# A change to a kernel

A Trainium2 kernel in raw Bass. Each change is traced through the code before it is run; then its result is given, and at the end why.

## The inputs

From the reference program:

~~~python
kernel_name = 'mk_sandwich_d2_jaxref_r4_e142e5'
~~~

The reference program's inputs, by name, type and shape:

~~~text
L0_attn_x: float32 [4, 1024, 256]
L0_attn_Wq: float32 [256, 256]
L0_attn_Wk: float32 [256, 256]
L0_attn_Wv: float32 [256, 256]
L0_attn_proj: float32 [256, 64]
L0_ffn_gate_w: float32 [8, 256]
L0_ffn_w_gate: float32 [8, 256, 352]
L0_ffn_w_up: float32 [8, 256, 352]
L0_ffn_w_down: float32 [8, 352, 256]
L0_ffn_sw_gate: float32 [256, 704]
L0_ffn_sw_up: float32 [256, 704]
L0_ffn_sw_down: float32 [704, 256]
L1_attn_Wq: float32 [256, 1024]
L1_attn_Wk: float32 [256, 1024]
L1_attn_Wv: float32 [256, 1024]
L1_attn_Wo: float32 [1024, 256]
L1_ffn_ln1_g: float32 [256]
L1_ffn_ln1_b: float32 [256]
L1_ffn_Wqkv: float32 [256, 768]
L1_ffn_Wproj: float32 [256, 256]
L1_ffn_ln2_g: float32 [256]
L1_ffn_ln2_b: float32 [256]
L1_ffn_Wgate: float32 [256, 8]
L1_ffn_W1: float32 [8, 256, 1024]
L1_ffn_b1: float32 [8, 1024]
L1_ffn_W2: float32 [8, 1024, 256]
L1_ffn_b2: float32 [8, 256]
~~~

## The kernel

This version passes the check below. Parts that the changes do not touch are left out, as marked.

~~~python
STOP = 4
from contextlib import ExitStack
import numpy as np
import concourse.bass as bass
from concourse import mybir
F32 = mybir.dt.float32
F32R = mybir.dt.float32r
BF16 = mybir.dt.bfloat16
I32 = mybir.dt.int32
U32 = mybir.dt.uint32
ALU = mybir.AluOpType
ACT = mybir.ActivationFunctionType
AX = mybir.AxisListType
P = 128
B, L, D = 4, 1024, 256
N = B * L
T = N // P
TB = L // P
KD = D // P
# ... lines 20 to 22 left out
E = 8
# ... lines 24 to 36 left out
        self.engine, self.sem, self.n = engine, sem, 0
    def step(self, instruction):
        self.n += 1
        instruction.then_inc(self.sem, 1)
        self.engine.wait_ge(self.sem, self.n)
# ... lines 42 to 55 left out
def norm_phase(nc, tag, x, ident, y=None, ysum=None, x_src=None, residual=True, xn=None, xT_sb=None,
# ... lines 57 to 61 left out
    with ExitStack() as ctx:
# ... lines 63 to 66 left out
        st = sb("st", [P, T, 6])
# ... lines 68 to 70 left out
        ot = sb("ot", [P, 2, KD, 2 * P]) if xT_dram is not None else None
# ... lines 72 to 79 left out
        def _(sp):
            if x_src is not None:
                sp.dma_start(x[:, :, :], tiles_of(x_src)).then_inc(x_in, 16)
            if zero is not None:
                zeros, rows = zero
# ... lines 85 to 174 left out
        def _(act):
# ... lines 176 to 182 left out
            with act.Fori(0, T // 4) as i:
                for u in range(2):
# ... lines 185 to 188 left out
                    if gain is None:
                        dst = ot[:, u, :, :] if xT_dram is not None else xT_sb[:, :, bass.ds(s * 2 * P, 2 * P)]
                        act.activation(dst, tp[u][:, :, :], ACT.Copy).then_inc(moved, 1)
                    else:
                        act.sem_inc(seen, 1)
                        for k in range(KD):
                            m = act.activation(xT_sb[:, k, bass.ds(s * 2 * P, 2 * P)], tp[u][:, k, :], ACT.Identity,
                                               scale=gain[0][:, k:k + 1], bias=gain[1][:, k:k + 1])
# ... lines 197 to 223 left out
def layer0_attention(nc, w, xn, xT, y, ident):
    C = 512
    with ExitStack() as ctx:
# ... lines 227 to 236 left out
        low = sb("low", [P, 2, C])
# ... lines 238 to 243 left out
        turn = [ps(f"turn{i}", [P, 4, P]) for i in range(2)]
        small = ps("small", [P, 512])
        num = [ps(f"num{i}", [P, 512]) for i in range(2)]
        w_in, w_turned, w_ok, pre_ok, low_ok, exp_ok, fm_ok, turn_ok, kt_ok, mid, mid_ok, num_ok, y_ok, ones_ok = (
# ... lines 248 to 302 left out
        def _(dve):
            dve.wait_ge(w_turned, 1)
            dve.tensor_copy(map_w[:, :, 0:PROJ], turn[0][:, 0:2, 0:PROJ])
            dve.tensor_copy(map_w[:, :, PROJ:2 * PROJ], turn[0][:, 2:4, 0:PROJ]).then_inc(w_ok, 1)
            dve.tensor_copy(wvT[:, :, :], turn[1][:, :, :].rearrange("p (k c) n -> p k (c n)", k=KD)).then_inc(w_ok, 1)
            dve.wait_ge(ones_ok, 1)
            with dve.Fori(0, B) as b:
                for c in range(2):
                    dve.wait_ge(pre_ok, b * 2 + c + 1)
                    dve.tensor_scalar(low[:, c, :], pre[c][:, :], 0.0, None, ALU.min).then_inc(low_ok, 1)
# ... lines 313 to 318 left out
                for c in range(2):
                    dve.wait_ge(turn_ok, b * 2 + c + 1)
                    dve.tensor_copy(kt[:, c * 4:c * 4 + 4, :], turn[c][:, :, PROJ:2 * PROJ]).then_inc(kt_ok, 1)
# ... lines 322 to 329 left out
        def _(act):
            act.sem_inc(y_ok, 2)
            with act.Fori(0, B) as b:
                for c in range(2):
                    act.wait_ge(low_ok, b * 2 + c + 1)
                    act.activation(low[:, c, :], low[:, c, :], ACT.Exp).then_inc(exp_ok, 1)
                for t in range(TB):
                    act.wait_ge(num_ok, b * TB + t + 1)
                    act.activation(y[:, b * TB + t, :], num[t % 2][:, 0:D + 1], ACT.Copy).then_inc(y_ok, 1)
# ... lines 339 to 364 left out
def route_phase(nc, tag, gate, gate_is_rows, xT, xn, ident, r, rows, capacity, shared=None):
    C = 512
    FT = (FS + P - 1) // P
    n_chunks = N // C
    with ExitStack() as ctx:
# ... lines 370 to 378 left out
        s, one, two, mask, work, offs = (sb(n, [P, T, E]) for n in ("s", "one", "two", "mask", "work", "offs"))
        rank = sb("rank", [P, T, E])
        col, m1, m2, keep = (sb(n, [P, T]) for n in ("col", "m1", "m2", "keep"))
        before = sb("before", [P, P])
# ... lines 383 to 391 left out
        pt = ps("pt", [P, T, E])
# ... lines 393 to 430 left out
        def shared_act(act, c):
# ... lines 432 to 436 left out
            for h in range(C // P // 2):
                act.wait_ge(down_ok, c * 2 + h + 1)
                act.activation(y[:, bass.ds(c * (C // P) + h * 2, 2), 0:D], pd[:, :, :], ACT.Copy).then_inc(out_ok, 1)
# ... lines 440 to 448 left out
        def _(sp):
# ... lines 450 to 453 left out
            if shared is not None:
                for dst, name in ((wg, "L0_ffn_sw_gate"), (wu, "L0_ffn_sw_up")):
                    sp.dma_start(dst[:, :, 0:FS], sw[name].rearrange("(k p) n -> p k n", p=P)).then_inc(sh_in, 16)
# ... lines 457 to 493 left out
        def _(act):
            for c in range(n_chunks):
# ... lines 496 to 498 left out
                act.activation(logT[:, c % 2, :], pl[0:E, :], ACT.Copy).then_inc(log_ok, 1)
            if shared is not None:
                shared_act(act, 0)
            act.wait_ge(low_ok, 1)
            act.activation(s[:, :, :], s[:, :, :], ACT.Exp).then_inc(exp_ok, 1)
# ... lines 504 to 507 left out
        def _(dve):
# ... lines 509 to 516 left out
            dve.tensor_tensor(s[:, :, :], pt[:, :, :], spread(col[:, :], E), ALU.subtract).then_inc(low_ok, 1)
# ... lines 518 to 534 left out
            dve.tensor_tensor(mask[:, :, :], one[:, :, :], two[:, :, :], ALU.add).then_inc(mask_ok, 1)
# ... lines 536 to 628 left out
def layer0_experts(nc, w, r, rows, outs, ident):
    FT = (F0 + P - 1) // P
    with ExitStack() as ctx:
# ... lines 632 to 649 left out
        py = ps("py", [P, D])
# ... lines 651 to 682 left out
            def step(j, slot, n, m):
                load(j, slot)
                store(j - 1, 1 - slot)
# ... lines 686 to 727 left out
            def step(j, slot, n, m):
                turn_x(j, slot, n)
                up(j, slot)
                down(j - 1, 1 - slot)
            walk(pe, head, step, lambda: down(BLOCKS0 - 1, 1))
        @block.scalar
        def _(act):
            def xT(j, slot):
                act.wait_ge(x_turned, j + 3)
                act.activation(xgT[:, slot, :, :], px[:, :, :], ACT.Copy).then_inc(xT_ok, 1)
# ... lines 738 to 740 left out
            def y(j, slot, n):
                act.wait_ge(y_done, j + 1)
                act.wait_ge(stored[slot], 16 * (n + 1))
                act.activation(yo[:, slot, :], py[:, :], ACT.Copy).then_inc(y_ok, 1)
# ... lines 745 to 747 left out
            def step(j, slot, n, m):
                xT(j, slot)
                silu(j, slot)
                y(j - 1, 1 - slot, m)
            walk(act, head, step, lambda: y(BLOCKS0 - 1, 1, BLOCKS0 // 2 - 1))
        @block.vector
        def _(dve):
            dve.sem_inc(h_ok, 2)
            def hidden(j, slot):
                dve.wait_ge(silu_ok, j + 1)
                dve.tensor_tensor(h[:, slot, :], sg[:, slot, :], pu[slot][:, 0:F0], ALU.mult).then_inc(h_ok, 1)
# ... lines 759 to 763 left out
            def step(j, slot, n, m):
                hiddenT(j - 1, 1 - slot)
                hidden(j, slot)
            walk(dve, lambda: hidden(0, 0), step, lambda: hiddenT(BLOCKS0 - 1, 1))
def combine_phase(nc, tag, r, outs, y, base_rows=None):
    R, fetched = FETCHES, r["fetched"]
    with ExitStack() as ctx:
# ... lines 771 to 783 left out
        def _(dve):
            with dve.Fori(0, T // R) as g:
                for u in range(R):
                    t = g * R + u
                    for i in range(2):
                        dve.wait_ge(fetched[u][i], 16 * (g + 1))
                        dve.scalar_tensor_tensor(out=y[:, t, 0:D], in0=got[:, u, i, :],
                                                 scalar=r["weight"][i][:, bass.ds(t, 1)], in1=y[:, t, 0:D],
                                                 op0=ALU.mult, op1=ALU.add).then_inc(added, 1)
# ... lines 793 to 801 stand in the diff
    n_pairs = B * pairs
    scale = dh ** -0.5
    n_prep = 4
    n_v = 2 if wide else 0
    n_ot = 2 if wide else 0
    n_out = 4 if wide else 0
    n_max = len(MAX_UNITS)
    NARROW = 64
    with ExitStack() as ctx:
# ... lines 811 to 814 left out
        if wide:
            xb = sb("xb", [P, 2, KD, L])
            wqk = sb("wqk", [P, 2, 3, KD, P])
            wo = sb("wo", [P, pairs, D])
            q1, q2, k1, k2 = ([[sb(f"{n}_{s}{c}", [P, L], F32R) for c in range(2)] for s in range(2)]
                              for n in ("q1", "q2", "k1", "k2"))
            o = sb("o", [P, TB, 2 * dh])
            oT = sb("oT", [P, L])
        else:
            qT, kT = ([sb(f"{n}_{s}", [P, L], F32R) for s in range(2)] for n in ("qT", "kT"))
            qc, kc = (sb(n, [P, TB, 2, NARROW]) for n in ("qc", "kc"))
            hi = sb("hi", [P, 2, TB, 2 * dh], F32R)
        v = [sb(f"v{s}", [P, TB, 2, dh + 1]) for s in range(2)]
        pt = [sb(f"pt{c}", [P, PT_AT[TB]]) for c in range(2)]
# ... lines 829 to 836 left out
        g = [ctx.enter_context(nc.psum_tensor(f"{tag}_g{i}", [P, SPAN], F32)) for i in range(2)]
        stp = [ctx.enter_context(nc.psum_tensor(f"{tag}_st{i}", [P, L], F32)) for i in range(2)]
        po = [ctx.enter_context(nc.psum_tensor(f"{tag}_po{i}", [P, 4, P], F32)) for i in range(2)]
        (consts, prep, hi_ok, prep_ok, dup_ok, v_mm, v_ok, mx, max_ok, m_ok, mt_mm, mt_ok, st, pt_ok, pv, o_ok,
         ot_mm, ot_ok, out_mm, out_ok, chain, low_ok, rec_ok) = (sem(n) for n in (
             "consts", "prep", "hi_ok", "prep_ok", "dup_ok", "v_mm", "v_ok", "mx", "max_ok", "m_ok", "mt_mm", "mt_ok",
             "st", "pt_ok", "pv", "o_ok", "ot_mm", "ot_ok", "out_mm", "out_ok", "chain", "low_ok", "rec_ok"))
        passed, chain_pool = sem("passed"), sem("chain_pool")
        wo_in = sem("wo_in")
        loaded = [sem(f"loaded{s}") for s in range(2)]
        rows_out = [sem(f"rows_out{c}") for c in range(2)]
        rows_in = [sem(f"rows_in{c}") for c in range(2)]
# ... lines 849 to 868 stand in the diff
                return [(k1[s][c], q1[s][c], slice(0, P)), (k2[s][c], q2[s][c], slice(0, dh + 2))]
            return [(kT[s], qT[s], head_rows(c, 3 * dh + 2))]
        @block.sync
        def _(sp):
            def load(i, s):
                b, p = i // pairs, i % pairs
                sp.dma_start(xb[:, s, :, :], xT_dram[:, :, bass.ds(b * L, L)]).then_inc(loaded[s], 16)
                for n, name in enumerate(("L1_attn_Wq", "L1_attn_Wk", "L1_attn_Wv")):
                    sp.dma_start(wqk[:, s, n, :, :],
                                 w[name].rearrange("(k p) n -> p k n", p=P)[:, :, bass.ds(p * P, P)])\
                      .then_inc(loaded[s], 16)
            def step(i, s, nxt, more):
                if wide and more:
                    sp.wait_ge(v_mm, n_v * (i + 1))
                    load(i + 2, s)
                if nxt:
                    for c in range(2):
                        sp.wait_ge(mt_ok, 2 * (i + 1) + c + 1)
                        dst = q2[1 - s][c][dh:dh + 2, :] if wide else qT[1 - s][NARROW * c + 3 * dh:
                                                                              NARROW * c + 3 * dh + 2, :]
                        sp.dma_start(m_dram[c].rearrange("h (t q) -> (h t) q", q=P), mt[:, c, :].bitcast(F32))\
                          .then_inc(rows_out[c], 16)
                        sp.wait_ge(rows_out[c], 16 * (i + 2))
                        sp.dma_start(dst.bitcast(F32), m_dram[c]).then_inc(rows_in[c], 16)
# ... lines 893 to 898 left out
            with sp.Fori(0, (n_pairs - 4) // 2) as j:
                step(j * 2 + 1, 1, True, True)
                step(j * 2 + 2, 0, True, True)
            step(n_pairs - 3, 1, True, True)
            step(n_pairs - 2, 0, True, False)
        @block.tensor
        def _(pe):
            fills = []
            def fill(i, i_of, reader, per_pair, index):
                n = len(fills)
                if n >= 2:
                    sem_, per, off, at = fills[-2]
                    pe.wait_ge(sem_, (i + off) * per + at + 1)
                fills.append((reader, per_pair, i_of, index))
# ... lines 913 to 952 stand in the diff
                diagonal = z == (tile + 1) * P
                m = pe.matmul(bank[:, 0:z - a], q_[rows, tile * P:(tile + 1) * P], k_[rows, a:z],
                              start=True, stop=not diagonal)
                if diagonal:
# ... lines 957 to 970 stand in the diff
                    for n, (k_, q_, rows) in enumerate(score_passes(s, c)):
                        last = n == len(score_passes(s, c)) - 1 and a != k * P
                        m = pe.matmul(stp[k % 2][:, a:z], k_[rows, k * P:(k + 1) * P], q_[rows, a:z],
                                      start=(n == 0), stop=last)
                    if a == k * P:
                        m = pe.matmul(stp[k % 2][:, a:a + P], ident16[:, :], lateT[:, :], start=False, stop=True)
                m.then_inc(st, 1)
            def weigh(i, s, c, k):
                pe.wait_ge(pt_ok, 2 * TB * i + c * TB + k + 3)
                if k == 0:
                    pe.wait_ge(o_ok, 2 * i + c)
                    if c == 0:
                        pe.wait_ge(v_ok, (n_v or 1) * (i + 1))
                for t in range(k, TB):
                    at = PT_AT[k] + (t - k) * P
                    m = pe.matmul(po[t // 4][:, t % 4, 0:dh + 1], pt[c][:, at:at + P], v[s][:, k, c, :],
# ... lines 987 to 1000 stand in the diff
                bank = fill(i, -1, out_ok, n_out, u)
                for h in range(2):
                    t = u * 2 + h
# ... lines 1004 to 1036 stand in the diff
                pe.wait_ge(wo_in, 16)
            walk(pe, step)
# ... lines 1039 to 1108 stand in the diff
                    src = q_src[:, bass.ds(b * TB, TB), bass.ds(n * D + p * 2 * dh, 2 * dh)]
                    dve.tensor_scalar(hi[:, n, :, :], src, scale if n == 0 else 1.0, None, ALU.mult).then_inc(hi_ok, 1)
                dve.wait_ge(hi_ok, 2 * (i + 2))
                for n in range(2):
                    for c in range(2):
                        src = q_src[:, bass.ds(b * TB, TB), bass.ds(n * D + p * 2 * dh + c * dh, dh)]
                        dst = (qc[:, :, c, dh:2 * dh], kc[:, :, c, 2 * dh:3 * dh])[n]
                        dve.scalar_tensor_tensor(out=dst, in0=src, scalar=scale if n == 0 else 1.0,
                                                 in1=hi[:, n, :, c * dh:(c + 1) * dh].bitcast(F32),
                                                 op0=ALU.mult, op1=ALU.subtract).then_inc(low_ok, 1)
            def max_unit(i, c, u, bank):
                tile, a, z = MAX_UNITS[u]
                dve.wait_ge(mx, 2 * n_max * (i + 1) + c * n_max + u + 1)
                dve.tensor_reduce(parts[c][:, tile, a // SPAN:a // SPAN + 1], bank[:, 0:z - a], AX.X, ALU.max)\
                   .then_inc(max_ok, 1)
            def minus_max(i, c):
                dve.wait_ge(max_ok, 2 * n_max * (i + 1) + (c + 1) * n_max)
                dve.tensor_reduce(neg[:, :], parts[c][:, :, :], AX.X, ALU.max, negate=True).then_inc(chain, 1)
                dve.wait_ge(chain, 2 * (2 * (i + 1) + c) + 1)
                dve.tensor_copy(mm[:, c, 0, :], neg[:, :]).then_inc(chain, 1)
                dve.wait_ge(chain, 2 * (2 * (i + 1) + c) + 2)
# ... lines 1130 to 1136 stand in the diff
                for h in range(2):
                    r = dve.reciprocal(rec[:, 4 * h:4 * h + 4], po[h][:, :, dh])
                r.then_inc(rec_ok, 1)
                dve.wait_ge(rec_ok, 2 * i + c + 1)
                if wide and c == 0:
                    dve.wait_ge(ot_mm, n_ot * i)
                for h in range(2):
                    if wide:
                        dst = o[:, 4 * h:4 * h + 4, c * dh:(c + 1) * dh]
                    else:
                        b, p = i // pairs, i % pairs
                        dst = q_src[:, bass.ds(b * TB + 4 * h, 4), bass.ds(p * 2 * dh + c * dh, dh)]
                    m = dve.tensor_tensor(dst, po[h][:, :, 0:dh], spread(rec[:, 4 * h:4 * h + 4], dh), ALU.mult)
                m.then_inc(o_ok, 1)
            def add_out(i, u, bank):
                dve.wait_ge(out_mm, n_out * (i - 1) + u + 1)
                b = (i - 1) // pairs
# ... lines 1154 to 1190 stand in the diff
        def _(pool):
            link = Chain(pool, chain_pool).step
            for c in range(2):
                link(pool.memset(parts[c][:, :, 1:2], MASKED))
            for s in range(2):
                if wide:
                    for c in range(2):
                        link(pool.memset(k2[s][c][dh:dh + 2, :].bitcast(F32), 1.0))
                link(pool.memset(v[s][:, :, :, dh:dh + 1], 1.0))
            if not wide:
                link(pool.memset(qc[:, :, :, :], 0.0))
                link(pool.memset(kc[:, :, :, :], 0.0))
                link(pool.memset(kc[:, :, :, 3 * dh:3 * dh + 2], 1.0))
# ... lines 1204 to 1206 left out
            pool.affine_select(out=late[:, :], in_=late[:, :], compare_op=ALU.is_ge, fill=MASKED, base=0,
                               pattern=[[-1, P]], channel_multiplier=1).then_inc(consts, 1)
            pool.affine_select(out=lateT[:, :], in_=lateT[:, :], compare_op=ALU.is_ge, fill=MASKED, base=0,
                               pattern=[[1, P]], channel_multiplier=-1).then_inc(consts, 1)
            pool.wait_ge(consts, 2)
            def copies(i, s):
                for n in range(2):
                    pool.wait_ge(hi_ok, n_prep * (i + 1) + 2 * n + 2)
                    pool.sem_inc(passed, 1)
                    for c in range(2):
                        rows, other = slice(c * dh, (c + 1) * dh), slice((1 - c) * dh, (2 - c) * dh)
                        if n == 0:
                            m = pool.tensor_copy(q2[s][c][0:dh, :], q1[s][c][rows, :].bitcast(F32))
                        else:
                            m = pool.tensor_copy(k1[s][c][other, :], k1[s][c][rows, :].bitcast(F32))
# ... lines 1222 to 1229 stand in the diff
                    for at in places:
# ... lines 1231 to 1244 stand in the diff
    with ExitStack() as ctx:
        def sb(name, shape, dt=F32):
            return ctx.enter_context(nc.sbuf_tensor(f"qkv_{name}", shape, dt))
        def sem(name):
            return ctx.enter_context(nc.semaphore(f"qkv_{name}"))
        half = HD // 2
        heads = 2 * H1
        raw = sb("raw", [P, KD, G])
        wt = sb("wt", [P, KD, G])
        cos, sin = (sb(n, [P, TB, half]) for n in ("cos", "sin"))
# ... lines 1255 to 1258 left out
        w_in, w_ok, staged, done, rotated, v_ok, prod_ok, seen = (
            sem(n) for n in ("w_in", "w_ok", "staged", "done", "rotated", "v_ok", "prod_ok", "seen"))
        block = ctx.enter_context(nc.Block())
        @block.sync
        def _(sp):
            sp.dma_start(raw[:, :, :], w["L1_ffn_Wqkv"].rearrange("(k p) n -> p k n", p=P)).then_inc(w_in, 16)
            for dst, src in ((cos, tables[0]), (sin, tables[1])):
                sp.dma_start(dst[:, :, :], tiles_of(src)).then_inc(w_in, 16)
# ... lines 1267 to 1275 left out
        def _(act):
            act.sem_inc(v_ok, 2)
            def copy_in(t, u):
                act.wait_ge(done, t + 1)
                act.activation(stage[:, u % 2, :, :], hT[:, :, bass.ds(t * P, P)], ACT.Copy).then_inc(staged, 1)
            with act.Fori(0, T // TB) as b:
                for u in range(TB):
# ... lines 1283 to 1285 left out
                    act.activation(qkv[:, t, 2 * D:G], pb[u % 2][:, :], ACT.Copy).then_inc(v_ok, 1)
        @block.tensor
        def _(pe):
            pe.sem_inc(done, 2)
            pe.wait_ge(w_ok, 6)
            with pe.Fori(0, T // TB) as b:
                for u in range(TB):
                    t = b * TB + u
                    pe.wait_ge(staged, t + 1)
                    pe.wait_ge(v_ok, t + 1)
# ... lines 1296 to 1320 left out
def output_phase(nc, w, ident, o, y):
    with ExitStack() as ctx:
# ... lines 1323 to 1326 left out
        oT = ctx.enter_context(nc.sbuf_tensor("op_oT", [P, 2, 4, P], F32))
        pt = [ctx.enter_context(nc.psum_tensor(f"op_pt{i}", [P, 4, P], F32)) for i in range(2)]
        py = [ctx.enter_context(nc.psum_tensor(f"op_py{i}", [P, 2, D], F32)) for i in range(2)]
# ... lines 1330 to 1363 left out
        def _(act):
            with act.Fori(0, T // 4) as i:
                for u in range(2):
                    s = i * 2 + u
                    act.wait_ge(turned, s + 3)
                    act.activation(oT[:, u, :, :], pt[u][:, :, :], ACT.Copy).then_inc(oT_ok, 1)
        @block.vector
        def _(dve):
            dve.sem_inc(added, 2)
            with dve.Fori(0, T // 4) as i:
                for u in range(2):
                    s = i * 2 + u
                    dve.wait_ge(done, s + 1)
                    rows = y[:, bass.ds(s * 2, 2), :]
                    dve.tensor_tensor(rows, py[u][:, :, :], rows, ALU.add).then_inc(added, 1)
def layer1_experts(nc, w, gain, rows, outs, ident):
# ... lines 1380 to 1382 left out
    with ExitStack() as ctx:
# ... lines 1384 to 1400 left out
        py = [ps(f"py{i}", [P, 2, D]) for i in range(2)]
# ... lines 1402 to 1410 left out
        def _(sp):
# ... lines 1412 to 1417 left out
            def load_x(q, s):
                sp.dma_start(xg[:, s, :, :], x_rows[:, bass.ds(q * (SPAN // P), SPAN // P), :]).then_inc(x_in[s], 16)
# ... lines 1420 to 1428 left out
            def step(q, v, e, more_x, more_w):
                if more_x:
                    sp.wait_ge(x_turned, q + 1)
                    load_x(q + 2, v % 2)
                store(q)
                if v % PER == PER - 1 and more_w:
                    load_w(e + 2, v // PER)
# ... lines 1436 to 1471 left out
            def step(q, v, j, more):
                ws = v // PER
                if v % PER == 0:
                    pe.wait_ge(w_in[ws], 48 * (j + 1))
                up(q, v % 2, ws)
                if more:
                    turn_x(q + 1, (v + 1) % 2, j * 2 + (v + 1) // 2)
                down(q, ws)
# ... lines 1480 to 1492 left out
            def step(q, v, j, more):
                for f in range(FT):
                    act.wait_ge(up_ok, q * FT + f + 1)
                    act.sem_inc(seen, 1)
                    act.activation(hid[:, f, :], ph[f % 2][:, :], ACT.Gelu,
                                   bias=b1[:, bass.ds(j * 2 + v // PER, 1), f:f + 1].rearrange("p o f -> p (o f)"))\
                       .then_inc(hid_ok, 1)
                if more:
                    scale_x(q + 1, (v + 1) % 2)
# ... lines 1502 to 1509 left out
            def step(q, v, j, more):
                for h in range(2):
                    dve.wait_ge(y_done, 2 * q + h + 1)
                    dve.wait_ge(stored[h], 16 * (q + 1))
                    dve.tensor_tensor(yo[:, h, :, :], py[h][:, :, :],
                                      b2[:, v // PER, :].unsqueeze(1).broadcast_to([P, 2, D]), ALU.add).then_inc(y_ok, 1)
# ... lines 1516 to 1522 left out
def load_gains(nc, ctx, w, ident):
    names = ("ln1_g", "ln1_b", "ln2_g", "ln2_b")
    cols = ctx.enter_context(nc.sbuf_tensor("gain_cols", [P, len(names) * KD], F32))
    with ExitStack() as inner:
        rows = inner.enter_context(nc.sbuf_tensor("gain_rows", [len(names) * KD, P], F32))
        turned = inner.enter_context(nc.psum_tensor("gain_turned", [P, len(names) * KD], F32))
        loaded, turned_ok = (inner.enter_context(nc.semaphore(f"gain_{n}")) for n in ("loaded", "turned_ok"))
        block = inner.enter_context(nc.Block())
        @block.sync
        def _(sp):
            for i, name in enumerate(names):
                sp.dma_start(rows[i * KD:(i + 1) * KD, :], w["L1_ffn_" + name].rearrange("(k p) -> k p", p=P))\
                  .then_inc(loaded, 16)
        @block.tensor
        def _(pe):
            pe.wait_ge(loaded, 16 * len(names))
            pe.transpose(turned[:, :], rows[:, :], ident[0:len(names) * KD, 0:len(names) * KD]).then_inc(turned_ok, 1)
# ... lines 1540 to 1545 left out
def build(nc, w, tables, out):
    with ExitStack() as ctx:
        def sb(name, shape, dt=F32):
            return ctx.enter_context(nc.sbuf_tensor(name, shape, dt))
        ident, zeros = sb("ident", [P, P]), sb("zeros", [P, D])
        flat = w["L0_attn_x"].rearrange("b l d -> (b l) d")
        result = out.rearrange("b l d -> (b l) d")
        rows = nc.dram_tensor("sorted_rows", (ROWS0, D), F32).ap()
# ... lines 1554 to 1558 left out
        xT_dram = nc.dram_tensor("xT", (P, KD, N), F32).ap()
# ... lines 1560 to 1633 left out
~~~

## The check

Each version is built for the chip and then run in the instruction-level simulator with its race detector on. The run must end, and the outputs must be finite and agree with the reference within bounds. A version can fail by a data race, a semaphore race, a deadlock, NaN or inf, wrong values, a read of memory that it has not written, or a refusal by the build. The simulator fills memory that was never written with NaN and refuses most reads of bytes that still belong to an earlier tile. The race detector takes semaphore waits and drains, with what follows from them, as order. Queue order serves between TensorE's matmuls and transposes, except in the row-tile case below; on another engine it does not order a compute instruction's write after an earlier compute instruction's read, whatever the distance. It also counts as data races, when nothing orders them, two engines on one PSUM bank and 32-partition quadrant, reads included; two matmuls from different row tiles of one tiling mode into one bank and quadrant; and two Pool instructions in which different Q7 cores both read or both write the same 16 partitions, the cores being counted from each operand's start partition. A wait on an engine's compute instruction covers its earlier compute instructions. Most reads of SBUF or PSUM bytes last written under another tensor's name are refused, padding included.

## Change 1, to the kernel above

~~~diff
--- before.py
+++ after.py
@@ -793,9 +793,52 @@
                         dve.wait_ge(added, 2 * t + i + 1)
 SPAN = 512
 MAX_UNITS = [(q, a, min(a + SPAN, (q + 1) * P)) for q in range(TB) for a in range(0, (q + 1) * P, SPAN)]
-MAX_SHARE = [0, 1, 2, 2, 2, 2, 2, 1]
 PT_AT = [sum(L - P * j for j in range(k)) for k in range(TB + 1)]
 MASKED = -1e30
+def attention_order(wide, cur, prev, nxt, bank):
+    n_max = len(MAX_UNITS)
+    beside = {(c, k): [] for c in range(2) for k in range(TB)}
+    if cur:
+        beside[0, 0].append(("turn", 1, 0))
+    if prev and wide:
+        for h in range(2):
+            beside[1, 2 + h].append(("ot", 0, h))
+        for u in range(4):
+            beside[1, 4 + u].append(("out", 0, u))
+    if nxt:
+        for u in range(4):
+            beside[0, u if wide else u // 2].append(("prep", 0, u))
+        if wide:
+            places = [(0, k) for k in (4, 5, 6, 7)] + [(1, k) for k in range(TB)]
+            places = [q for q in places for _ in range(2)]
+            for h in range(2):
+                beside[1, h].append(("v", 0, h))
+        else:
+            places = [(0, k) for k in range(2, TB) for _ in range(2)]
+            places += [(1, k) for k, n in enumerate((1, 1, 2, 2, 2, 2, 1, 1)) for _ in range(n)]
+        for m, at in enumerate(places):
+            beside[at].append(("max", m // n_max, m % n_max))
+        beside[1, 3 if wide else 1].append(("turn", 0, 0))
+    order = []
+    for c in range(2):
+        for k in range(TB):
+            main = []
+            if cur:
+                main.append(("score", c, k))
+            if c == 0 and prev or c == 1 and cur:
+                main.append(("weigh", 1 - c, k))
+            extra = beside[c, k]
+            mixed = []
+            for m in main:
+                mixed += extra[:1] + [m]
+                extra = extra[1:]
+            for name, a, n in mixed + extra:
+                if name in ("score", "weigh"):
+                    order.append((name, a, n, None))
+                else:
+                    order.append((name, a, n, bank))
+                    bank = 1 - bank
+    return order, bank
 def attention_phase(nc, tag, wide, ident, q_src, out_cols, w=None, xT_dram=None, y=None):
     dh = DK if wide else HD
     pairs = (HA if wide else H1) // 2
@@ -849,20 +892,25 @@
         m_dram = [nc.dram_tensor(f"{tag}_m{c}", (2, L), F32).ap() for c in range(2)]
         block = ctx.enter_context(nc.Block())
         def walk(engine, step):
-            step(-1, 1, False, False, True)
-            step(0, 0, True, False, True)
-            with engine.Fori(0, (n_pairs - 2) // 2) as j:
-                step(j * 2 + 1, 1, True, True, True)
-                step(j * 2 + 2, 0, True, True, True)
-            step(n_pairs - 1, 1, True, True, False)
-            step(n_pairs, 0, False, True, False)
-        def shares(k):
-            return range(sum(MAX_SHARE[:k]), sum(MAX_SHARE[:k + 1]))
+            bank = 0
+            def one(i, s, cur, prev, nxt, nxt2):
+                nonlocal bank
+                order, bank = attention_order(wide, cur, prev, nxt, bank)
+                step(i, s, order, nxt, nxt2)
+            one(-1, 1, False, False, True, True)
+            one(0, 0, True, False, True, True)
+            with engine.Fori(0, (n_pairs - 4) // 2) as j:
+                one(j * 2 + 1, 1, True, True, True, True)
+                one(j * 2 + 2, 0, True, True, True, True)
+            one(n_pairs - 3, 1, True, True, True, True)
+            one(n_pairs - 2, 0, True, True, True, False)
+            one(n_pairs - 1, 1, True, True, False, False)
+            one(n_pairs, 0, False, True, False, False)
         def head_rows(c, n):
             return slice(NARROW * c, NARROW * c + n)
         def max_operands(s, c):
             if wide:
-                return q1[s][c], k1[s][c], slice(0, P)
+                return q1[s][c], k1[s][c], slice(c * dh, (c + 1) * dh)
             return qT[s], kT[s], head_rows(c, dh)
         def score_passes(s, c):
             if wide:
@@ -913,40 +961,35 @@
                 return g[n % 2]
             def shift():
                 fills[:] = [(a, b_, off - 1, d) for a, b_, off, d in fills]
-            def project(i, s):
+            def project(i, s, u):
+                n, h = u // 2, u % 2
+                if u == 0:
+                    if wide:
+                        pe.wait_ge(loaded[s], 64 * ((i + 1) // 2 + 1))
+                    else:
+                        pe.wait_ge(low_ok, 4 * (i + 2))
+                        pe.wait_ge(dup_ok, 4 * (i + 2))
+                bank = fill(i, 1, prep_ok, n_prep, u)
                 if wide:
-                    pe.wait_ge(loaded[s], 64 * ((i + 1) // 2 + 1))
-                if not wide:
-                    pe.wait_ge(low_ok, 4 * (i + 2))
-                    pe.wait_ge(dup_ok, 4 * (i + 2))
-                for n in range(2):
-                    for h in range(2):
-                        u = n * 2 + h
-                        bank = fill(i, 1, prep_ok, n_prep, u)
-                        if wide:
-                            for k in range(KD):
-                                m = pe.matmul(bank[:, :], wqk[:, s, n, k, :], xb[:, s, k, h * SPAN:(h + 1) * SPAN],
-                                              start=(k == 0), stop=(k == KD - 1))
-                        else:
-                            for t in range(4):
-                                m = pe.transpose(bank[:, t * P:(t + 1) * P],
-                                                 (qc, kc)[n][:, h * 4 + t, :, :].rearrange("p c n -> p (c n)"),
-                                                 ident[:, :])
-                        m.then_inc(prep, 1)
-            def project_v(i, s):
-                for h in range(n_v):
-                    bank = fill(i, 1, v_ok, n_v, h)
+                    for k in range(KD):
+                        m = pe.matmul(bank[:, :], wqk[:, s, n, k, :], xb[:, s, k, h * SPAN:(h + 1) * SPAN],
+                                      start=(k == 0), stop=(k == KD - 1))
+                else:
                     for t in range(4):
-                        for k in range(KD):
-                            m = pe.matmul(bank[:, t * P:(t + 1) * P],
-                                          xb[:, s, k, (h * 4 + t) * P:(h * 4 + t + 1) * P], wqk[:, s, 2, k, :],
-                                          start=(k == 0), stop=(k == KD - 1))
-                    m.then_inc(v_mm, 1)
+                        m = pe.transpose(bank[:, t * P:(t + 1) * P],
+                                         (qc, kc)[n][:, h * 4 + t, :, :].rearrange("p c n -> p (c n)"), ident[:, :])
+                m.then_inc(prep, 1)
+            def project_v(i, s, h):
+                bank = fill(i, 1, v_ok, n_v, h)
+                for t in range(4):
+                    for k in range(KD):
+                        m = pe.matmul(bank[:, t * P:(t + 1) * P],
+                                      xb[:, s, k, (h * 4 + t) * P:(h * 4 + t + 1) * P], wqk[:, s, 2, k, :],
+                                      start=(k == 0), stop=(k == KD - 1))
+                m.then_inc(v_mm, 1)
             def max_unit(i, s, c, u):
                 if u == 0 and c == 0:
-                    if wide:
-                        pe.wait_ge(dup_ok, 4 * (i + 2))
-                    pe.wait_ge(prep_ok, n_prep * (i + 2))
+                    pe.wait_ge(hi_ok if wide else prep_ok, n_prep * (i + 2))
                 tile, a, z = MAX_UNITS[u]
                 bank = fill(i, 1, max_ok, 2 * n_max, c * n_max + u)
                 q_, k_, rows = max_operands(s, c)
@@ -957,14 +1000,17 @@
                     m = pe.matmul(bank[:, z - a - P:z - a], ident16[:, :], late[:, :], start=False, stop=True)
                 m.then_inc(mx, 1)
             def turn_max(i, c):
-                pe.wait_ge(m_ok, 2 * (i + 1) + c + 1)
-                bank = fill(i, 1, mt_ok, 2, c)
+                pe.wait_ge(m_ok, 2 * (i + 1 - c) + c + 1)
+                bank = fill(i, 1 - c, mt_ok, 2, c)
                 pe.transpose(bank[0:2 * TB, 0:P], mm[:, c, :, :].rearrange("p h t -> p (h t)").bitcast(F32),
                              ident[:, :]).then_inc(mt_mm, 1)
             def score(i, s, c, k):
                 pe.wait_ge(pt_ok, 2 * TB * i + c * TB + k + 1)
                 if k == 0:
                     pe.wait_ge(rows_in[c], 16 * (i + 1))
+                    if wide and c == 0:
+                        pe.wait_ge(dup_ok, 4 * (i + 1))
+                        pe.wait_ge(prep_ok, n_prep * (i + 1))
                 spans = [(a, z) for a, z in ((0, SPAN), (SPAN, L)) if z > k * P]
                 for a, z in spans:
                     a = max(a, k * P)
@@ -987,14 +1033,13 @@
                                   start=(k == 0 and t % 4 == 0), stop=(t == k), skip_group_check=True)
                 if k == TB - 1:
                     m.then_inc(pv, 1)
-            def turn_o(i):
-                for h in range(n_ot):
-                    if h == 0:
-                        pe.wait_ge(o_ok, 2 * i)
-                    bank = fill(i, -1, ot_ok, n_ot, h)
-                    for t in range(4):
-                        m = pe.transpose(bank[:, t * P:(t + 1) * P], o[:, h * 4 + t, :], ident[:, :])
-                    m.then_inc(ot_mm, 1)
+            def turn_o(i, h):
+                if h == 0:
+                    pe.wait_ge(o_ok, 2 * i)
+                bank = fill(i, -1, ot_ok, n_ot, h)
+                for t in range(4):
+                    m = pe.transpose(bank[:, t * P:(t + 1) * P], o[:, h * 4 + t, :], ident[:, :])
+                m.then_inc(ot_mm, 1)
             def project_o(i, u):
                 if u == 0:
                     pe.wait_ge(ot_ok, n_ot * i)
@@ -1004,33 +1049,24 @@
                     m = pe.matmul(bank[:, h * D:(h + 1) * D], oT[:, t * P:(t + 1) * P], wo[:, (i - 1) % pairs, :],
                                   start=True, stop=True)
                 m.then_inc(out_mm, 1)
-            def step(i, s, cur, prev, nxt):
-                if nxt:
-                    project(i, 1 - s)
-                for k in range(TB):
-                    if cur:
-                        score(i, s, 0, k)
-                    if prev:
-                        weigh(i - 1, 1 - s, 1, k)
-                    if nxt:
-                        for u in shares(k):
-                            max_unit(i, 1 - s, 0, u)
-                if nxt:
-                    project_v(i, 1 - s)
-                    turn_max(i, 0)
-                if prev:
-                    turn_o(i)
-                for k in range(TB):
-                    if cur:
-                        score(i, s, 1, k)
-                        weigh(i, s, 0, k)
-                    if prev and 2 <= k < 2 + n_out:
-                        project_o(i, k - 2)
-                    if nxt:
-                        for u in shares(k):
-                            max_unit(i, 1 - s, 1, u)
-                if nxt:
-                    turn_max(i, 1)
+            def step(i, s, order, nxt, nxt2):
+                for name, c, n, _ in order:
+                    if name == "score":
+                        score(i, s, c, n)
+                    elif name == "weigh":
+                        weigh(i - c, s if c == 0 else 1 - s, c, n)
+                    elif name == "prep":
+                        project(i, 1 - s, n)
+                    elif name == "v":
+                        project_v(i, 1 - s, n)
+                    elif name == "max":
+                        max_unit(i, 1 - s, c, n)
+                    elif name == "turn":
+                        turn_max(i, c)
+                    elif name == "ot":
+                        turn_o(i, n)
+                    else:
+                        project_o(i, n)
                 shift()
             pe.wait_ge(consts, 2)
             if wide:
@@ -1039,70 +1075,58 @@
         @block.scalar
         def _(act):
             act.sem_inc(pt_ok, 2)
-            def high(i, s):
-                for n in range(2):
-                    for h in range(2):
-                        u = n * 2 + h
-                        at = slice(h * SPAN, (h + 1) * SPAN)
-                        act.wait_ge(prep, n_prep * (i + 1) + u + 1)
-                        if wide:
-                            for c in range(2):
-                                rows = slice(c * dh, (c + 1) * dh)
-                                m = act.activation((q1, k1)[n][s][c][rows, at], g[u % 2][rows, :], ACT.Copy,
-                                                   scale=scale if n == 0 else 1.0)
-                            m.then_inc(hi_ok, 1)
-                        else:
-                            act.activation((qT, kT)[n][s][:, at], g[u % 2][:, :], ACT.Copy).then_inc(prep_ok, 1)
-            def values(i, s):
-                for h in range(n_v):
-                    act.wait_ge(v_mm, n_v * (i + 1) + h + 1)
+            def high(i, s, u, bank):
+                n, h = u // 2, u % 2
+                at = slice(h * SPAN, (h + 1) * SPAN)
+                act.wait_ge(prep, n_prep * (i + 1) + u + 1)
+                if wide:
                     for c in range(2):
-                        m = act.activation(v[s][:, h * 4:h * 4 + 4, c, 0:dh],
-                                           g[h % 2][:, :].rearrange("p (t c n) -> p t c n", t=4, c=2)[:, :, c, :],
-                                           ACT.Copy)
-                    m.then_inc(v_ok, 1)
-            def exps(i, c):
-                for k in range(TB):
-                    act.wait_ge(st, 2 * TB * i + c * TB + k + 1)
-                    act.activation(pt[c][:, PT_AT[k]:PT_AT[k + 1]], stp[k % 2][:, k * P:L], ACT.Exp)\
-                       .then_inc(pt_ok, 1)
-            def outT(i, nxt):
-                for h in range(n_ot):
-                    act.wait_ge(ot_mm, n_ot * (i - 1) + h + 1)
-                    n = (n_prep + n_max + n_v + 1 if nxt else 0) + h
-                    act.activation(oT[:, h * SPAN:(h + 1) * SPAN], g[n % 2][:, :], ACT.Copy).then_inc(ot_ok, 1)
-            def step(i, s, cur, prev, nxt):
-                if nxt:
-                    high(i, 1 - s)
-                if cur:
-                    exps(i, 0)
-                if nxt:
-                    values(i, 1 - s)
-                if prev:
-                    outT(i, nxt)
-                if cur:
-                    exps(i, 1)
+                        rows = slice(c * dh, (c + 1) * dh)
+                        m = act.activation((q1, k1)[n][s][c][rows, at], bank[rows, :], ACT.Copy,
+                                           scale=scale if n == 0 else 1.0)
+                    m.then_inc(hi_ok, 1)
+                else:
+                    act.activation((qT, kT)[n][s][:, at], bank[:, :], ACT.Copy).then_inc(prep_ok, 1)
+            def values(i, s, h, bank):
+                act.wait_ge(v_mm, n_v * (i + 1) + h + 1)
+                for c in range(2):
+                    m = act.activation(v[s][:, h * 4:h * 4 + 4, c, 0:dh],
+                                       bank[:, :].rearrange("p (t c n) -> p t c n", t=4, c=2)[:, :, c, :], ACT.Copy)
+                m.then_inc(v_ok, 1)
+            def exp(i, c, k):
+                act.wait_ge(st, 2 * TB * i + c * TB + k + 1)
+                act.activation(pt[c][:, PT_AT[k]:PT_AT[k + 1]], stp[k % 2][:, k * P:L], ACT.Exp).then_inc(pt_ok, 1)
+            def outT(i, h, bank):
+                act.wait_ge(ot_mm, n_ot * (i - 1) + h + 1)
+                act.activation(oT[:, h * SPAN:(h + 1) * SPAN], bank[:, :], ACT.Copy).then_inc(ot_ok, 1)
+            def step(i, s, order, nxt, nxt2):
+                for name, c, n, bank in order:
+                    if name == "prep":
+                        high(i, 1 - s, n, g[bank])
+                    elif name == "score":
+                        exp(i, c, n)
+                    elif name == "v":
+                        values(i, 1 - s, n, g[bank])
+                    elif name == "ot":
+                        outT(i, n, g[bank])
             walk(act, step)
         @block.vector
         def _(dve):
-            def low(i, s):
-                for n in range(2):
-                    for h in range(2):
-                        u = n * 2 + h
-                        at = slice(h * SPAN, (h + 1) * SPAN)
-                        dve.wait_ge(hi_ok, n_prep * (i + 1) + u + 1)
-                        for c in range(2):
-                            rows = slice(c * dh, (c + 1) * dh)
-                            if n == 0:
-                                dst = q1[s][c][(1 - c) * dh:(2 - c) * dh, at]
-                            else:
-                                dst = k2[s][c][0:dh, at]
-                            m = dve.scalar_tensor_tensor(out=dst, in0=g[u % 2][rows, :],
-                                                         scalar=scale if n == 0 else 1.0,
-                                                         in1=(q1, k1)[n][s][c][rows, at].bitcast(F32),
-                                                         op0=ALU.mult, op1=ALU.subtract)
-                        m.then_inc(prep_ok, 1)
-            def stack(i, s):
+            def low(i, s, u, bank):
+                n, h = u // 2, u % 2
+                at = slice(h * SPAN, (h + 1) * SPAN)
+                dve.wait_ge(hi_ok, n_prep * (i + 1) + u + 1)
+                for c in range(2):
+                    rows = slice(c * dh, (c + 1) * dh)
+                    if n == 0:
+                        dst = q1[s][c][(1 - c) * dh:(2 - c) * dh, at]
+                    else:
+                        dst = k2[s][c][0:dh, at]
+                    m = dve.scalar_tensor_tensor(out=dst, in0=bank[rows, :], scalar=scale if n == 0 else 1.0,
+                                                 in1=(q1, k1)[n][s][c][rows, at].bitcast(F32),
+                                                 op0=ALU.mult, op1=ALU.subtract)
+                m.then_inc(prep_ok, 1)
+            def stack(i):
                 b, p = (i + 1) // pairs, (i + 1) % pairs
                 dve.wait_ge(prep, n_prep * (i + 1))
                 for n in range(2):
@@ -1130,7 +1154,7 @@
                 dve.tensor_tensor(mm[:, c, 1, :], neg[:, :], mm[:, c, 0, :].bitcast(F32), ALU.subtract)\
                    .then_inc(m_ok, 1)
             def max_rows(i, c, bank):
-                dve.wait_ge(mt_mm, 2 * (i + 1) + c + 1)
+                dve.wait_ge(mt_mm, 2 * (i + 1 - c) + c + 1)
                 dve.tensor_copy(mt[:, c, :], bank[0:2 * TB, 0:P]).then_inc(mt_ok, 1)
             def normalise(i, s, c):
                 dve.wait_ge(pv, 2 * i + c + 1)
@@ -1154,37 +1178,24 @@
                 rows = y[:, bass.ds(b * TB + u * 2, 2), :]
                 dve.tensor_tensor(rows, bank[:, :].rearrange("p (t d) -> p t d", t=2), rows, ALU.add)\
                    .then_inc(out_ok, 1)
-            def step(i, s, cur, prev, nxt):
-                n = 0
-                if nxt:
-                    (low if wide else stack)(i, 1 - s)
-                    n += n_prep
-                    for u in range(n_max):
-                        max_unit(i, 0, u, g[(n + u) % 2])
-                    n += n_max
-                    minus_max(i, 0)
-                if prev:
-                    normalise(i - 1, 1 - s, 1)
-                if nxt:
-                    n += n_v
-                    max_rows(i, 0, g[n % 2])
-                    n += 1
-                if prev:
-                    n += n_ot
-                for k in range(TB):
-                    if prev and 2 <= k < 2 + n_out:
-                        add_out(i, k - 2, g[n % 2])
-                        n += 1
-                    if nxt:
-                        for u in shares(k):
-                            max_unit(i, 1, u, g[n % 2])
-                            n += 1
-                if nxt:
-                    minus_max(i, 1)
-                if cur:
-                    normalise(i, s, 0)
-                if nxt:
-                    max_rows(i, 1, g[n % 2])
+            def step(i, s, order, nxt, nxt2):
+                for name, c, n, bank in order:
+                    if name == "prep" and wide:
+                        low(i, 1 - s, n, g[bank])
+                    elif name == "max":
+                        max_unit(i, c, n, g[bank])
+                        if n == n_max - 1:
+                            minus_max(i, c)
+                        if n == 2 and c == 0 and nxt2 and not wide:
+                            stack(i + 1)
+                    elif name == "turn":
+                        max_rows(i, c, g[bank])
+                    elif name == "out":
+                        add_out(i, n, g[bank])
+                    elif name == "weigh" and n == TB - 1:
+                        normalise(i - c, s if c == 0 else 1 - s, c)
+            if not wide:
+                stack(-1)
             dve.wait_ge(consts, 2)
             walk(dve, step)
         @block.gpsimd
@@ -1222,8 +1233,7 @@
                         m.then_inc(dup_ok, 1)
                         pool.wait_ge(dup_ok, 4 * (i + 1) + 2 * n + c + 1)
                         pool.sem_inc(passed, 1)
-            def stack_high(i, s):
-                b, p = (i + 1) // pairs, (i + 1) % pairs
+            def stack_high(i):
                 pool.wait_ge(hi_ok, 2 * (i + 2))
                 pool.sem_inc(passed, 1)
                 for n, places in ((0, (0, 2)), (1, (0, 1))):
@@ -1231,14 +1241,22 @@
                         pool.tensor_copy((qc, kc)[n][:, :, :, at * dh:(at + 1) * dh],
                                          hi[:, n, :, :].bitcast(F32).rearrange("p t (c n) -> p t c n", c=2))\
                             .then_inc(dup_ok, 1)
+            def copy_v(i, s):
+                b, p = (i + 1) // pairs, (i + 1) % pairs
                 pool.wait_ge(pv, 2 * i if not isinstance(i, int) or i >= 0 else 0)
                 pool.sem_inc(passed, 1)
                 pool.tensor_copy(v[s][:, :, :, 0:dh],
                                  q_src[:, bass.ds(b * TB, TB), bass.ds(2 * D + p * 2 * dh, 2 * dh)]
                                  .rearrange("p t (c n) -> p t c n", c=2)).then_inc(v_ok, 1)
-            def step(i, s, cur, prev, nxt):
-                if nxt:
-                    (copies if wide else stack_high)(i, 1 - s)
+            def step(i, s, order, nxt, nxt2):
+                if wide and nxt:
+                    copies(i, 1 - s)
+                if not wide and nxt2:
+                    stack_high(i + 1)
+                if not wide and nxt:
+                    copy_v(i, 1 - s)
+            if not wide:
+                stack_high(-1)
             walk(pool, step)
 def qkv_phase(nc, w, tables, hT, qkv):
     G = 3 * D
~~~

### Trace

1. The diff, hunk by hunk.
- `MAX_SHARE` goes. `attention_order` makes one list per step of score, weigh, prep, v, max, turn, ot and out, with the `g` bank for each fill.
- `walk` carries `bank` and adds `nxt2`; its loop has `(n_pairs - 4) // 2` trips.
- `max_operands` (wide) reads rows `c * dh` to `(c + 1) * dh` of `q1`, `k1`.
- PE: `project`, `project_v`, `turn_o` are split per unit. The wide max waits on `hi_ok`; the wide score waits on `dup_ok` and `prep_ok`. Turn 1 moves to the next step.
- ACT: `high`, `values`, `exp`, `outT` per unit.
- DVE: `low` per unit, and `stack` (`hi`, `qc`, `kc`) runs one pair ahead, with `stack(-1)` before the walk.
- Pool: `stack_high` one pair ahead, with `stack_high(-1)` before the walk, and `copy_v` separate.

2. Are all maximum units placed? `MAX_UNITS` has one unit for each q of 0..3 and two for each q of 4..7, so `n_max` = 12 and 24 are needed. Wide places: (4 + 8) * 2 = 24. Narrow: 6 * 2 + (1+1+2+2+2+2+1+1) = 24. In wide, c=0's last unit is at (1,1) and turn 0 at (1,3). In narrow, c=0's last is at (0,7) and turn 0 at (1,1). Each turn follows its maxima.

3. Does the bank parity hold across `Fori`? A full wide step fills turn 1 + ot 2 + out 4 + prep 4 + v 2 + max 24 + turn 1 = 38. A full narrow step fills 1 + 4 + 24 + 1 = 30. Both are even. Steps -1 and 0 in wide fill 31 and 32, so every trip begins on bank 1. PE uses `g[n % 2]` with n = `len(fills)`, and ACT and DVE get the same parity from the list. It closes.

4. Are the trips right? The walk takes -1, 0, then 1..n_pairs-4, then n_pairs-3, -2, -1 and n_pairs. Slots alternate 1,0,1,0. `nxt2` is false from n_pairs-2 on, where pair i+2 = n_pairs does not exist. It closes.

5. Does the delayed turn count correctly? In step 0, `turn_max(0, 1)` waits on `m_ok` >= 2 * (0 + 1 - 1) + 1 + 1 = 2. Pair 0 supplied two increments in step -1. `max_rows(0, 1, bank)` waits on `mt_mm` >= 2, and SP waits on `mt_ok` >= 2 in its step -1. `score(0, 0, 1, 0)` waits on `rows_in[1]` >= 16, while turn 1 sits earlier, at (0,0), so no cycle forms there. For a middle i = 5 the wait is `m_ok` >= 12, again that pair's second increment. Rewriting `mt[:, 1]` follows a PE transpose issued after the score that waited on `rows_in[1]`, so the previous DMA read is over.

6. Can the narrower wide maximum read something unwritten? Rows `c * dh` hold ACT's high part in both operands, and `pe.wait_ge(hi_ok if wide else prep_ok, n_prep * (i + 2))` covers all four units. DVE's low part and Pool's copy write the other 64 partitions. The maximum is slightly approximate, but numerator and denominator are shifted alike. The full operands are needed by score, which now waits on `dup_ok` >= 4 * (i + 1) and `prep_ok` >= n_prep * (i + 1). The row-tile change between c=0 and c=1 reuses a bank only after `fill` waited on the reader of two fills back. It closes.

7. Is there a wait cycle around `o`? At (0,7) of step i DVE runs `normalise(i - 1, ..., 1)`; PE's ot at (1,2) waits on `o_ok` >= 2i, which that supplies. `normalise(i, s, 0)` waits on `ot_mm` >= 2i, supplied by (1,3), earlier in the order. Out units from (1,4) wait on `ot_ok` >= 2i from ACT. No cycle.

8. Narrow stacking inside the walk: in step i DVE runs `stack(i + 1)` after max unit 2. It waits on `prep` >= 4 * (i + 2), pair i+1's transposes, issued at (0,0) and (0,1). Those transposes waited on `low_ok` and `dup_ok` >= 4 * (i + 2), so the earlier readers of `hi` are finished too. Pool's `stack_high(i + 1)` waits on `hi_ok` >= 2 * (i + 3), which `stack(i + 1)` meets. Ordered.

9. The stacking before the walk. Pool begins the narrow block with
`link(pool.memset(qc[:, :, :, :], 0.0))`, `link(pool.memset(kc[:, :, :, :], 0.0))` and `link(pool.memset(kc[:, :, :, 3 * dh:3 * dh + 2], 1.0))`, and only later increments `consts`. DVE now runs
`if not wide: stack(-1)` and after it `dve.wait_ge(consts, 2)`.
Does anything inside `stack(-1)` order it after the memsets? With i = -1, `dve.wait_ge(prep, n_prep * (i + 1))` is a wait for 0 and holds at once. DVE writes `hi[:, 0]` and `hi[:, 1]`, each incrementing `hi_ok`. `dve.wait_ge(hi_ok, 2 * (i + 2))` waits for 2, which are DVE's own increments. Next come the `scalar_tensor_tensor` writes to `qc[:, :, c, dh:2 * dh]` and `kc[:, :, c, 2 * dh:3 * dh]`. No wait involves Pool.

10. Could another chain give the order? The memsets are linked on `chain_pool`, which `stack` never waits on. The printed DVE body begins with function definitions and goes straight to `stack(-1)`. Before the change, the first stack call came from `walk`, below the `consts` wait; the move takes it above. The Trainium skill states that engines have separate instruction streams and meet only through semaphores. The memset of `qc` covers the very bytes DVE writes, so these are two unordered writes by two engines. If the memset lands late it also zeroes pair 0's low parts.

11. Is Pool's own early call affected? `stack_high(-1)` comes after `pool.wait_ge(consts, 2)`, and its two affine selects follow the linked memsets. Those copies are ordered. `copy_v(-1, 0)` writes `v[0][..., 0:dh]`, after the linked memset of its last column. Only DVE's side is open.

12. Weighing: the schedule, banks, turn counts and wide path close. The one fault is in the narrow phase's prologue, where DVE's `stack(-1)` writes `qc` and `kc` with no order against Pool's memsets. The missing edge exists on every schedule, so the race detector is expected to report it on those bytes before any value is compared.

Verdict before the run: it fails with a data race (chance of passing: 4 in 100).

### Result

The version failed with a data race.

~~~text
RaceCondition: Single-core race (core 0)
WRITE(a2_qc) without proper synchronization with prior op WRITE(a2_qc) which is DVE instruction #3065, but this WRITE is only synchronized with DVE instructions through #3062.
Prior Instruction I-10325 : DVE TensorScalarPtr wait:S[a2_hi_ok]>=2 out=[dt.float32@a2_qc_set+16:[[1024, 128], [128, 8], [1, 16]]] in=[dt.float32@qkv_set:[[24576, 128], [768, 8], [1, 16]], 0.25, dt.float32@a2_hi_set:[[512, 128], [32, 8], [1, 16]]] op0=AluOpType.mult reverse0=False op1=AluOpType.subtract reverse1=False apply_transpose=False is_tensor_scalar_addr=False is_scalar_tensor_tensor=True is_tensor_tensor_scan=False negate_second_output=False  update:S[a2_low_ok]++1
Current Instruction I-11191 :  PL Memset wait:S[a2_chain_pool]>=4 out=[dt.float32@a2_qc_set:[[1024, 128], [1, 1024]]] mode=Const constant=0  update:S[a2_chain_pool]++1
~~~

## Trying a fix

Steps 9 and 10 found this fault: `a2_qc` is written by the DVE TensorScalarPtr I-10325 of `stack(-1)`, which waits only for `a2_hi_ok` >= 2, and by the Pool Memset I-11191. The repair must put `dve.wait_ge(consts, 2)` above that call.

~~~diff
--- before.py
+++ after.py
@@ -1195,7 +1195,7 @@
                     elif name == "weigh" and n == TB - 1:
                         normalise(i - c, s if c == 0 else 1 - s, c)
+            dve.wait_ge(consts, 2)
             if not wide:
                 stack(-1)
-            dve.wait_ge(consts, 2)
             walk(dve, step)
         @block.gpsimd
~~~

Pool increments `consts` only after its linked memsets of `qc` and `kc`, so both are ordered before DVE's writes. No cycle arises: Pool waits for `hi_ok` only in `stack_high(-1)`, after it has issued both `consts` increments. No count changes and stacking still runs one pair ahead. The remaining risk is a second fault hidden in the reordered narrow phase or in left-out lines; the waits recounted there close, so a pass is likely. Chance of passing: 88 in 100.

The patched version passed the check.

The run confirms the moved `consts` wait. The patched version was not run on a chip. It is a cure: DVE's writes to `qc` and `kc` now follow Pool's memsets on any schedule, and `stack` still runs one pair ahead. Given up is the overlap of the first `hi` writes with Pool's set-up. In the forecast, "only in `stack_high(-1)`" is false: Pool's `copies` and the later `stack_high(i + 1)` wait on `hi_ok` too, also below `consts`. Its "must" is too strong as well: a wait on `consts` inside `stack(-1)`, between the `hi` writes and the first write to `qc`, would also order the writes to `qc` and `kc`.

## Why change 1 failed

The rule comes from the stated check: overlapping writes by two engines need an order that follows from semaphore waits or drains, and a wait that an engine's own increments satisfy gives none to the other engine. In the kernel before the change, `stack` ran only inside `walk`, below the `consts` wait, which protected these lines.

A chip is exposed too. The skill's architecture page says engines run in parallel and synchronize only through semaphores. How often the memset would land late was not run.

The trace in hindsight. Steps 9 and 10 decided it, and step 11 rightly cleared Pool's own early call. Recounts agree on 24 maximum units, 38 wide and 30 narrow fills per full step, and threshold 12 for i = 5. Step 6 does not treat the `ident16` mask matmul, which uses all rows of `ident16`, in the same bank as the narrower maximum matmul. The patched version keeps that code and passes in the simulator, as it does with the banks, turn counts and wait chains of steps 2 to 8. The race on `kc` has the same missing edge, but the message names only `qc`; the moved wait stands before both writes.

To carry over. When work is hoisted from a loop into a prologue, check that it is still ordered after another engine's initialisation of the same buffer, and evaluate its own waits at the first index, where they may be for 0 or met by its own engine.
